# A change to a kernel

A Trainium2 kernel in raw Bass. Each change is traced through the code before it is run; then its result is given, and at the end why.

## The inputs

From the reference program:

~~~python
kernel_name = 'mk_perceiver_d2_seqx_r2_3ed189'
~~~

The reference program's inputs, by name, type and shape:

~~~text
x: float32 [8, 64, 512]
ctx_768: float32 [8, 1601, 384]
mask_BxS2_bk0: bool [8, 1601]
mask_BxS_bf1: bool [8, 64]
mask_BxS2_bf1: bool [8, 1601]
L0_xattn_ln_x_g: float32 [384]
L0_xattn_ln_x_b: float32 [384]
L0_xattn_ln_l_g: float32 [512]
L0_xattn_ln_l_b: float32 [512]
L0_xattn_qn_g: float32 [64]
L0_xattn_kn_g: float32 [64]
L0_xattn_Wq: float32 [512, 512]
L0_xattn_Wkv: float32 [1024, 384]
L0_xattn_Wlkv: float32 [1024, 512]
L0_xattn_Wo: float32 [512, 512]
L0_xattn_bo: float32 [512]
L0_attn_qkv_w: float32 [512, 1536]
L0_attn_qkv_b: float32 [1536]
L0_attn_out_w: float32 [512, 512]
L0_attn_out_b: float32 [512]
L0_ffn_Wg_s: float32 [1024, 512]
L0_ffn_Wu_s: float32 [1024, 512]
L0_ffn_Wd_s: float32 [512, 1024]
L0_ffn_Wg: float32 [8, 1024, 512]
L0_ffn_Wu: float32 [8, 1024, 512]
L0_ffn_Wd: float32 [8, 512, 1024]
L0_ffn_Wr: float32 [8, 512]
L0_ffn_rb: float32 [8]
L1_xattn_Wq: float32 [512, 128]
L1_xattn_Wk: float32 [384, 128]
L1_xattn_Wv: float32 [384, 512]
L1_xattn_W_film_in: float32 [512, 1024]
L1_xattn_b_film_in: float32 [1024]
L1_xattn_W_film_out: float32 [512, 1024]
L1_xattn_b_film_out: float32 [1024]
L1_xattn_g_norm_in: float32 [512]
L1_xattn_b_norm_in: float32 [512]
L1_xattn_g_norm_out: float32 [512]
L1_xattn_b_norm_out: float32 [512]
L1_xattn_g_ffn: float32 [512]
L1_xattn_b_ffn: float32 [512]
L1_xattn_W1: float32 [512, 2048]
L1_xattn_b1: float32 [2048]
L1_xattn_W2: float32 [2048, 512]
L1_xattn_b2: float32 [512]
L1_xattn_log_dt: float32 [512]
L1_xattn_A_re: float32 [512, 64]
L1_xattn_A_im: float32 [512, 64]
L1_xattn_C_re: float32 [512, 64]
L1_xattn_C_im: float32 [512, 64]
L1_xattn_D_skip: float32 [512]
L1_xattn_mod_gate: float32 []
L1_attn_wq: float32 [512, 512]
L1_attn_wk: float32 [512, 32]
L1_attn_wv: float32 [512, 32]
L1_attn_wo: float32 [512, 512]
L1_ffn_Wr: float32 [512, 8]
L1_ffn_W1: float32 [8, 512, 2048]
L1_ffn_W2: float32 [8, 2048, 512]
~~~

## The kernel

This version passes the check below. Parts that the changes do not touch are left out, as marked.

~~~python
from contextlib import ExitStack
import numpy as np
import concourse.bass as bass
from concourse import mybir
ALU = mybir.AluOpType
ACT = mybir.ActivationFunctionType
AXX = mybir.AxisListType.X
F32 = mybir.dt.float32
F32R = mybir.dt.float32r
BF16 = mybir.dt.bfloat16
U8 = mybir.dt.uint8
P = 128
NB, SEQ, D = 8, 64, 512
TOK = NB * SEQ
NT = TOK // P
KD = D // P
CTX, DC = 1601, 384
# ... lines 18 to 23 left out
MASKED = -1e30
FIRST = 1
class Steps:
    def __init__(self, eng, sem, base=0):
        self.eng, self.sem, self.n, self.base = eng, sem, 0, base
    def did(self, ins):
        ins.then_inc(self.sem, 1)
        self.n += 1
    def wait(self):
        self.eng.wait_ge(self.sem, self.base + self.n)
# ... lines 34 to 49 left out
class Stage:
# ... lines 51 to 60 left out
    def sb(self, name, shape, dt=F32):
        return self.ctx.enter_context(self.nc.sbuf_tensor(f"{self.name}_{name}", shape, dt))
    def ps(self, name, shape, dt=F32):
        return self.ctx.enter_context(self.nc.psum_tensor(f"{self.name}_{name}", shape, dt))
    def sem(self, name):
        self.sems.append(self.nc.alloc_semaphore(f"{self.name}_{name}"))
        return self.sems[-1]
# ... lines 68 to 76 left out
class Norm:
# ... lines 78 to 84 left out
        self.own, self.inverted = s.sem(f"{name}_own"), s.sem(f"{name}_inverted")
    def on_vector(self, dve, src, dst, turn=0):
# ... lines 87 to 93 left out
        dve.reciprocal(self.rstd[:], self.rstd[:]).then_inc(self.inverted, 1)
        dve.wait_ge(self.inverted, turn + 1)
        for t in range(n):
            dve.tensor_scalar(dst[:, t, :], src[:, t, :], self.mv[:, t, 0:1], self.rstd[:, t:t + 1],
                              ALU.subtract, ALU.mult).then_inc(self.normed, 1)
# ... lines 99 to 108 left out
def transpose_tokens(pe, turned_psum, src, ident, ready, filled, drained=None, n=NT):
    pe.wait_ge(*ready)
# ... lines 111 to 116 left out
def xattn0(g):
# ... lines 118 to 134 left out
    with Stage(nc, "a") as s:
# ... lines 136 to 170 left out
        top = s.sb("top", [P, 2, 2])
        shared_top = s.sb("shared_top", [P, 2, 2])
        total = s.sb("total", [P, 2, 2])
# ... lines 174 to 203 left out
        means_full, centred = s.sem("means_full"), s.sem("centred")
# ... lines 205 to 210 left out
        scores_full, scores_out = s.sem("scores_full"), s.sem("scores_out")
# ... lines 212 to 250 left out
        def _(sp):
# ... lines 252 to 282 left out
            sp.wait_ge(centred, KC)
# ... lines 284 to 297 left out
            sp.wait_ge(scores_full, NB * PAIRS)
# ... lines 299 to 311 left out
        def _(pool):
# ... lines 313 to 327 left out
            for b in range(NB):
# ... lines 329 to 332 left out
                pool.tensor_scalar(mask[:], mask8[:, b % 2, :], MASKED, -MASKED, ALU.mult, ALU.add).then_inc(mask_ready, 1)
                pool.wait_ge(mask_ready, b + 1)
                if b >= 1:
                    pool.wait_ge(scores_full, PAIRS * b)
# ... lines 337 to 341 left out
            pool.tensor_tensor(g.x[:], g.x[:], bo[:].unsqueeze(1).to_broadcast([P, NT, D]), ALU.add).then_inc(x_biased, 1)
        @block.vector
        def _(dve):
# ... lines 345 to 386 left out
            def take_scores(b, p):
# ... lines 388 to 390 left out
                dve.wait_ge(scores_full, n + 1)
                for h in range(2):
                    if n >= 2:
                        dve.wait_ge(turned_probs, 4 * (n - 2) + 3 + h)
                    dve.tensor_tensor_reduce(out=probs[:, n % 2 * 2 + h, :].rearrange("p (c n) -> p c n", c=2),
                                             in0=sc[h][:, :, 0:BANK], in1=mask[:].rearrange("p (c n) -> p c n", c=2),
                                             scale=1.0, scalar=3e38, op0=ALU.add, op1=ALU.min,
                                             accum_out=top[:, n % 2, h:h + 1]).then_inc(scores_out, 1)
# ... lines 399 to 430 left out
            def put_latent_v(t):
                dve.wait_ge(latent_v_full, t + 1)
                dve.wait_ge(v_bias_out, 1)
                dve.tensor_tensor(latent_v[:, t, :], head_bank(t), v_bias[:], ALU.subtract).then_inc(latent_v_out, 1)
# ... lines 435 to 448 left out
            for k in range(KC):
                dve.tensor_tensor(wk_centred[:, k, :], wk[:, k, :], sc[0][:, 1, :], ALU.subtract).then_inc(centred, 1)
# ... lines 451 to 490 left out
        def _(act):
# ... lines 492 to 501 left out
            def square(b, t):
# ... lines 503 to 511 left out
            def put_keys(b, t):
                n, m = CT * b + t, size(t)
                act.wait_ge(turned_keys, n + 1)
                act.activation(k_T[:, :, t * P:t * P + m], turned[t % 2][:, :, 0:m], ACT.Copy).then_inc(keys_out, 1)
# ... lines 516 to 520 left out
            def put_second(b, p, q):
# ... lines 522 to 525 left out
                act.activation(probs_place(2 * p + 1, q), probs_bank(1, q), ACT.Copy).then_inc(second_out, 1)
# ... lines 527 to 533 left out
            def put_back(n):
# ... lines 535 to 546 left out
                act.activation(mixed_T[:, n % 2, :, :], turned_mix, ACT.Copy).then_inc(back_out, 1)
# ... lines 548 to 559 left out
            def put_queries(n):
# ... lines 561 to 565 left out
                else:
                    act.activation(dst[:, :, t * P:(t + 1) * P], turned_bank(n), ACT.Copy).then_inc(q_out, 1)
            def put_v_bias():
                act.wait_ge(v_bias_full, 1)
                act.activation(v_bias[:], head_bank(0), ACT.Copy).then_inc(v_bias_out, 1)
                act.wait_ge(v_bias_full, 2)
                act.activation(v_bias_T[:], head_bank(1)[:, 0:4], ACT.Copy).then_inc(v_bias_out, 1)
# ... lines 573 to 651 left out
        def _(pe):
# ... lines 653 to 660 left out
            def project(b, t):
# ... lines 662 to 670 left out
                cols = slice(t % 2 * P, (t % 2 + 1) * P)
# ... lines 672 to 686 left out
            def scores(b, p):
# ... lines 688 to 696 left out
                for c in range(2):
                    for h in range(2):
                        r = slice(h * SEQ, (h + 1) * SEQ)
# ... lines 700 to 704 left out
                last.then_inc(scores_full, 1)
            def swap_tops(n):
                pe.wait_ge(scores_out, 2 * n + 2)
                side_free()
                pe.matmul(side[:, DC:DC + 2], swap[:], top[:, n % 2, :], start=True, stop=True).then_inc(swapped, 1)
                wrote["swaps"] += 1
            def add_totals(n):
                pe.wait_ge(exped, 2 * n + 2)
                side_free()
                pe.matmul(side[:, DC + 2:DC + 4], both[:], total[:, n % 2, :], start=True, stop=True
# ... lines 715 to 750 left out
            for k in range(KC):
                last = pe.matmul(sc[0][:, 0, :], bias[:, k:k + 1].to_broadcast([P, P]), wk[:, k, :], start=(k == 0),
# ... lines 753 to 759 left out
            pe.wait_ge(centred, KC)
# ... lines 761 to 789 left out
            def bias_of_values():
                pe.wait_ge(wv_early_in, 16)
                pe.wait_ge(heads_made, 2 * NT - 1)
                for k in range(KC):
                    last = pe.matmul(head_bank(0), bias[:, k:k + 1].to_broadcast([P, P]), wv_early[:, k, :],
# ... lines 795 to 812 left out
            def output_heads(p):
# ... lines 814 to 821 left out
                for k in range(KC):
                    for h in range(2):
                        at = (2 * p + h) * SEQ
                        pe.matmul(out[h], wv[:, k, at:at + SEQ], mixed_place(k, 2 * p + h), start=(k == 0), stop=False,
                                  skip_group_check=True)
                for odd in range(2):
                    r = slice(odd * SEQ, (odd + 1) * SEQ)
                    for b in range(odd, NB, 2):
                        for h in range(2):
                            at = slice((2 * p + h) * SEQ, (2 * p + h + 1) * SEQ)
                            last = pe.matmul(out[h][:, b * SEQ:(b + 1) * SEQ], latent_v[r, b // 2, at],
                                             latent_probs[r, b // 2, at], start=False, stop=(b == NB - 1),
                                             skip_group_check=True)
# ... lines 835 to 850 left out
            for b in range(NB):
# ... lines 852 to 891 left out
                scores(b, 0)
                some(4)
                swap_tops(n)
                for p in range(PAIRS):
                    if p + 1 < PAIRS:
                        scores(b, p + 1)
# ... lines 898 to 919 left out
                if p + 1 < PAIRS:
                    for t in range(3):
                        mix_tile(n + 1, t)
                turn_mix(n)
                if p + 1 < PAIRS:
                    for t in range(3, 7):
                        mix_tile(n + 1, t)
                output_heads(p)
                if p + 1 < PAIRS:
                    for t in range(7, CT):
                        mix_tile(n + 1, t)
                output_tokens(p)
def causal_attention(g, name, w_dram, n_k, rope, v_dram, v_cols, wo_dram, bias_dram, scale):
    nc, d = g.nc, g.dram
    H, HD = 16, 32
    NQK = 4 + n_k
    NPROJ = NQK * (2 if rope else 1)
    with Stage(nc, name) as s:
        w = s.sb("w", [P, KD, NPROJ * P])
# ... lines 939 to 952 stand in the diff
            half = s.sb("half", [P, TOK])
            cos = s.sb("cos", [P, TOK])
            sin = s.sb("sin", [P, TOK])
        else:
# ... lines 957 to 970 stand in the diff
        block = s.block()
        R_PROJ = NT
        R_V = R_PROJ + NPROJ
        R_TILE = R_V + NT
        R_Y = R_TILE + 4 * NT
        W_HALVES = 2
        SIDE_IN = 16 * (2 if rope else 3)
        @block.sync
        def _(sp):
            sp.dma_start(w[:, 0:KD // 2, :], d[w_dram][:, 0:KD // 2, :]).then_inc(qk_in, 16)
            if rope:
                sp.dma_start(cos[:], d["rope_cos"]).then_inc(side_in, 16)
                sp.dma_start(sin[:], d["rope_sin"]).then_inc(side_in, 16)
            else:
                sp.dma_start(bias[:], d[bias_dram + "_qk"]).then_inc(side_in, 16)
                sp.dma_start(bias_v[:], rows(d[bias_dram + "_v"])).then_inc(side_in, 16)
                sp.dma_start(bias_o[:], rows(d[bias_dram + "_o"])).then_inc(side_in, 16)
            sp.dma_start(wo[:], d[wo_dram]).then_inc(o_in, 16)
            sp.wait_ge(v_ready, 1)
            sp.dma_start(v_swapped[0:SEQ, :, :], v[SEQ:P, :, :]).then_inc(v_moved, 16)
# ... lines 991 to 1005 stand in the diff
                                   ALU.add).then_inc(biased, 1)
        @block.vector
        def _(dve):
            own = Steps(dve, dve_own)
            norm.on_vector(dve, g.x, g.hn)
            dve.wait_ge(side_in, SIDE_IN)
            if rope:
                for n in range(NQK):
                    u = R_PROJ + 2 * n
                    dve.wait_ge(ring_full, u + 1)
                    own.did(dve.tensor_tensor(qk_T[:, n, :], flat(ring[u % 4]), cos[:], ALU.mult))
                    own.wait()
                    dve.sem_inc(ring_out, 1)
                    dve.wait_ge(ring_full, u + 2)
                    own.did(dve.tensor_tensor(half[:], flat(ring[(u + 1) % 4]), sin[:], ALU.mult))
                    own.wait()
                    dve.sem_inc(ring_out, 1)
                    dve.tensor_tensor(qk_T[:, n, :], qk_T[:, n, :], half[:], ALU.add).then_inc(heads_ready, 1)
                    dve.wait_ge(heads_ready, n + 1)
            else:
                for n in range(NQK):
                    u = R_PROJ + n
                    dve.wait_ge(ring_full, u + 1)
# ... lines 1029 to 1035 stand in the diff
                if rope:
                    own.did(dve.tensor_copy(v[:, t, :], part))
                else:
# ... lines 1039 to 1073 stand in the diff
                dve.wait_ge(ring_full, R_Y + t + 1)
                dve.tensor_tensor(g.x[:, t, :], flat(ring[(R_Y + t) % 4]), g.x[:, t, :], ALU.add).then_inc(x_out, 1)
        @block.scalar
        def _(act):
            act.dma_start(w[:, KD // 2:KD, :], d[w_dram][:, KD // 2:KD, :]).then_inc(qk_in, 16)
            act.dma_start(wv[:], d[v_dram]).then_inc(v_in, 16)
            norm.on_scalar(act, g.eps[:])
            for t in range(NT):
                act.wait_ge(ring_full, t + 1)
# ... lines 1083 to 1089 stand in the diff
                if t + 1 < NT:
                    exponentiate(t + 1)
                if t >= 2:
                    act.wait_ge(ring_full, R_TILE + 4 * (t - 2) + 4)
                for j in range(2):
                    u = R_TILE + 4 * t + j
                    act.wait_ge(ring_full, u + 1)
                    act.activation(probs_T[:, t % 2, 4 * j:4 * j + 4, :], ring[u % 4][:],
                                   ACT.Copy).then_inc(ring_out, 1)
                u = R_TILE + 4 * t + 2
                act.wait_ge(ring_full, u + 2)
                for cp in range(2):
                    act.activation(o_T[:, cp::2, t * P:(t + 1) * P], ring[(u + cp) % 4][:, 0:2, :],
                                   ACT.Copy).then_inc(ring_out, 1)
        @block.tensor
        def _(pe):
            pe.wait_ge(norm.normed, NT)
            for t in range(NT):
                for k in range(KD):
                    last = pe.transpose(ring[t][:, k, :], g.hn[:, t, k * P:(k + 1) * P], g.ident[:])
                last.then_inc(ring_full, 1)
            pe.wait_ge(qk_in, 16 * W_HALVES)
            for n in range(NPROJ):
                u = R_PROJ + n
                pe.wait_ge(ring_out, max(u - 3, NT))
                col = (n // 2 + n % 2 * NQK) if rope else n
                for k in range(KD):
# ... lines 1117 to 1123 stand in the diff
                for k in range(KD):
# ... lines 1125 to 1136 stand in the diff
                        for b in range(2):
                            rows_b = slice(b * SEQ, b * SEQ + SEQ)
# ... lines 1139 to 1156 stand in the diff
                pe.wait_ge(ring_out, u)
                if t == 0:
                    pe.wait_ge(v_moved, 32)
                for half_c in range(2):
                    for i in range(4):
                        for b in range(2):
                            for cp in range(2):
                                h = (2 * half_c + cp) * 4 + i
                                at = slice(cp * SEQ, cp * SEQ + SEQ)
                                tok = slice(b * SEQ, b * SEQ + SEQ)
                                cols = slice(h * HD, (h + 1) * HD) if v_cols > HD else slice(0, HD)
                                values = v if cp == b else v_swapped
                                last = pe.matmul(ring[(u + cp) % 4][i * HD:(i + 1) * HD, half_c, tok],
                                                 values[at, t, cols], probs_T[at, t % 2, 2 * i + half_c, tok],
                                                 start=True, stop=True)
                last.then_inc(ring_full, 2)
            pe.wait_ge(ring_out, R_Y)
            for t in range(NT):
                pe.wait_ge(o_in, 16)
# ... lines 1176 to 1179 left out
                last.then_inc(ring_full, 1)
def flat(bank):
    return bank[:].rearrange("p k n -> p (k n)")
E_N = 8
TOP = 2
def choose(dve, own, probs, above, equal, before, rank, chosen):
    mine = probs[:].unsqueeze(3).to_broadcast([P, NT, E_N, E_N])
    other = probs[:].unsqueeze(2).to_broadcast([P, NT, E_N, E_N])
    own.did(dve.tensor_tensor(above[:], other, mine, ALU.is_gt))
    own.did(dve.tensor_tensor(equal[:], other, mine, ALU.is_equal))
    own.wait()
    flat_equal = equal[:].rearrange("p t e f -> p t (e f)")
    own.did(dve.tensor_tensor(flat_equal, flat_equal, before[:].unsqueeze(1).to_broadcast([P, NT, E_N * E_N]),
# ... lines 1193 to 1196 left out
    own.did(dve.tensor_reduce(rank[:], above[:], AXX, ALU.add))
# ... lines 1198 to 1202 left out
def shared_and_routed_experts(g):
# ... lines 1204 to 1223 left out
    for u, (t, c) in enumerate(order):
        for part in range(2):
            key = (owner(t), c, part)
            if key not in wide_of:
                wide_of[key] = len(wide_first)
# ... lines 1229 to 1231 left out
            wide_last[wide_of[key]] = u
        key = (owner(t), c)
        if key not in down_of:
            down_of[key] = len(down_first)
# ... lines 1236 to 1238 left out
        down_last[down_of[key]] = u
# ... lines 1240 to 1243 left out
    for u in range(UNITS + 2):
        if 1 <= u <= UNITS:
            uses.append(("hidden", u - 1))
# ... lines 1247 to 1250 left out
    with Stage(nc, "c") as s:
# ... lines 1252 to 1255 left out
        before = s.sb("before", [P, E_N * E_N])
# ... lines 1257 to 1279 left out
        hidden = s.sb("hidden", [P, 2, D])
# ... lines 1281 to 1283 left out
        picked = ss.tmp[:].rearrange("p a b -> p (a b)").rearrange("p (n d) -> p n d", d=D)
        gate_up = [s.ps(f"gate_up{i}", [P, D]) for i in range(4)]
        turn = [s.ps(f"turn{i}", [P, KD, P]) for i in range(2)]
        y = [s.ps(f"y{i}", [P, D]) for i in range(2)]
# ... lines 1288 to 1290 left out
        ones_made, zeroed, cleared = s.sem("ones_made"), s.sem("zeroed"), s.sem("cleared")
# ... lines 1292 to 1313 left out
        def _(sp):
# ... lines 1315 to 1318 left out
            sp.wait_ge(zeroed, 1)
            sp.dma_start(g.dispatch_dram.rearrange("(n p) d -> p n d", p=P),
                         y_rows[:, 0, :].unsqueeze(1).to_broadcast([P, ROUTED, D])).then_inc(cleared, 16)
# ... lines 1322 to 1360 left out
        def _(pool):
            pool.memset(y_rows[:, 0, :], 0.0).then_inc(zeroed, 1)
            pool.memset(ones[:], 1.0).then_inc(ones_made, 1)
            pool.wait_ge(ones_made, 1)
            pool.affine_select(out=lower[:], in_=ones[:], compare_op=ALU.is_ge, fill=0.0, base=-1, pattern=[[1, P]],
                               channel_multiplier=-1).then_inc(ones_made, 1)
# ... lines 1367 to 1376 left out
            for t in range(NT):
                for k in range(TOP):
                    pool.indirect_dma_start(out=picked[:, t * TOP + k, :], out_offset=None, in_=g.y_dram[:, :],
# ... lines 1380 to 1382 left out
        def _(dve):
            own = Steps(dve, dve_own)
            norm.on_vector(dve, g.x, g.hn)
            def choose_experts():
                dve.wait_ge(probs_ready, 1)
                choose(dve, own, probs, above, equal, before, chosen, weight[:])
                dve.sem_inc(chosen_ready, 1)
            def make_slots():
                dve.wait_ge(counted, 1)
                total = y[1][:, NT * E_N:2 * NT * E_N].rearrange("p (t e) -> p t e", t=NT)
# ... lines 1393 to 1395 left out
                for t in range(NT):
                    own.did(dve.tensor_tensor(count[:, t + 1, :], count[:, t, :], total[:, t, :], ALU.add))
# ... lines 1398 to 1406 left out
                dve.sem_inc(count_out, 1)
                pairs = above[:, 0, :, :]
                own.did(dve.tensor_tensor(pairs, before[:].rearrange("p (e f) -> p e f", e=E_N),
                                          over[:].unsqueeze(1).to_broadcast([P, E_N, E_N]), ALU.mult))
                own.wait()
                own.did(dve.tensor_reduce(over_before[:], pairs, AXX, ALU.add))
# ... lines 1413 to 1418 left out
                own.did(dve.scalar_tensor_tensor(out=moved, in0=place[:], scalar=P - 0.5,
                                                 in1=step[:].unsqueeze(1).to_broadcast([P, NT, E_N]), op0=ALU.is_gt,
                                                 op1=ALU.mult))
                own.did(dve.tensor_tensor(place[:], place[:], table[:, E_N:2 * E_N].unsqueeze(1)
                                          .to_broadcast([P, NT, E_N]), ALU.add))
# ... lines 1424 to 1428 left out
                own.did(dve.tensor_reduce(slot_f[:, 0, :], place[:], AXX, ALU.max))
                own.did(dve.tensor_reduce(slot_f[:, 1, :], place[:], AXX, ALU.add))
                own.wait()
                own.did(dve.tensor_tensor(slot_f[:, 1, :], slot_f[:, 1, :], slot_f[:, 0, :], ALU.subtract))
# ... lines 1433 to 1435 left out
                own.did(dve.tensor_tensor(later, over_end[0:1, :].unsqueeze(1).to_broadcast([1, OVER, E_N]),
                                          table[0:1, 2 * E_N:].rearrange("p (j e) -> p j e", j=OVER), ALU.is_le))
                own.wait()
                own.did(dve.tensor_reduce(expert_f[:], later, AXX, ALU.add))
# ... lines 1440 to 1442 left out
                dve.sem_inc(experts_ready, 1)
            def make_shares():
                for k in range(TOP):
                    mine = equal[:, :, k, :]
# ... lines 1447 to 1457 left out
            dve.tensor_tensor(probs[:], y[0][:, 0:NT * E_N].rearrange("p (t e) -> p t e", t=NT),
                              bias[:].unsqueeze(1).to_broadcast([P, NT, E_N]), ALU.add).then_inc(biased, 1)
            choose_experts()
            for u in range(UNITS + 2):
                if u < UNITS:
                    dve.wait_ge(silu_ready, u + 1)
                    dve.wait_ge(wide_done, u + 1)
                    if u >= 2:
                        dve.wait_ge(turn_full, use_of["hidden", u - 2] + 1)
# ... lines 1467 to 1487 left out
        def _(act):
            norm.on_scalar(act, g.eps[:])
            for t in range(NT):
                act.wait_ge(head_full, t + 1)
                act.activation(g.hT[:, :, t * P:(t + 1) * P],
                               gate_up[t][:].rearrange("p (k n) -> p k n", k=KD), ACT.Copy).then_inc(head_out, 1)
            def rows_turned(t):
# ... lines 1495 to 1498 left out
                act.activation(h_rows[:, t % 3], turn[n % 2][:], ACT.Copy).then_inc(rows_out, 1)
# ... lines 1500 to 1502 left out
            for u in range(UNITS + 2):
# ... lines 1504 to 1508 left out
                if 1 <= u <= UNITS:
# ... lines 1510 to 1513 left out
                    act.activation(hidden_T[:, (u - 1) % 2], turn[n % 2][:], ACT.Copy).then_inc(hidden_out, 1)
# ... lines 1515 to 1519 left out
                for t in range(FRONT, TILES - BACK):
                    if last_unit[t] + 2 == u:
# ... lines 1522 to 1525 left out
                        act.activation(y_rows[:, j % 2, :], y[t % 2][:], ACT.Copy).then_inc(y_copied, 1)
# ... lines 1527 to 1613 left out
def capacity_experts(g):
    nc, d = g.nc, g.dram
    F = 2048
    FC = F // P
    CAP = -(-TOK * TOP * 5 // (4 * E_N))
# ... lines 1619 to 1626 left out
    with Stage(nc, "f") as s:
# ... lines 1628 to 1630 left out
        before = s.sb("before", [P, E_N * E_N])
# ... lines 1632 to 1652 left out
        hidden = s.sb("hidden", [P, FC, CAP])
# ... lines 1654 to 1669 left out
        turned_full, turned_out, routed, centred = (s.sem("turned_full"), s.sem("turned_out"), s.sem("routed"),
                                                    s.sem("centred"))
# ... lines 1672 to 1677 left out
        ring_full, ring_out = s.sem("ring_full"), s.sem("ring_out")
# ... lines 1679 to 1685 left out
        def _(sp):
            def load_w1(n):
                if n >= CHUNKS:
                    e, c = divmod(n - CHUNKS, 2)
                    sp.wait_ge(ring_full, e * N_RING + W1_READ[c])
                sp.dma_start(w1[:, n % CHUNKS], d["L1_ffn_W1"][n // 2, n % 2]).then_inc(w1_in[n % CHUNKS], 16)
            def load_w2(n):
                if n >= CHUNKS:
                    e, c = divmod(n - CHUNKS, 2)
                    sp.wait_ge(ring_full, e * N_RING + W2_READ[c])
# ... lines 1696 to 1716 left out
        def _(pool):
# ... lines 1718 to 1721 left out
            pool.affine_select(out=earlier[:], in_=earlier[:], compare_op=ALU.is_gt, fill=0.0, base=0,
                               pattern=[[P, NT], [-1, TOK]], channel_multiplier=1).then_inc(pool_own, 1)
# ... lines 1724 to 1745 left out
        def _(dve):
# ... lines 1747 to 1754 left out
            dve.tensor_tensor(probs[:], logits, stat[:].unsqueeze(2).to_broadcast([P, NT, E_N]),
                              ALU.subtract).then_inc(centred, 1)
# ... lines 1757 to 1764 left out
            dve.sem_inc(gates_ready, 1)
            def place_tokens(e):
# ... lines 1767 to 1770 left out
                for t in range(NT):
                    mine = gate[:, t, e:e + 1]
# ... lines 1773 to 1784 left out
            def take_tokens(e):
# ... lines 1786 to 1794 left out
                dve.sem_inc(tokens_ready, 1)
# ... lines 1796 to 1801 left out
            def find_slots():
                mine = place[:].rearrange("p e t -> p t e")
# ... lines 1804 to 1835 left out
        def _(act):
            act.dma_start(numbers[:], d["token_numbers"]).then_inc(r_in, 16)
            norm.on_scalar(act, g.eps[:])
            for t in range(NT):
                act.wait_ge(turned_full, t + 1)
                act.activation(g.hT[:, :, t * P:(t + 1) * P], acc[t][:].rearrange("p (k n) -> p k n", k=KD),
                               ACT.Copy).then_inc(turned_out, 1)
            act.wait_ge(centred, 1)
            act.activation(probs[:], probs[:], ACT.Exp).then_inc(exped, 1)
            act.wait_ge(r_in, 80)
            act.activation(gate[:, :, E_N], numbers[:], ACT.Copy).then_inc(numbered, 1)
            act.wait_ge(pool_own, 1)
            act.dma_start(g.y_dram[0:1, :], zero[:]).then_inc(zero_stored, 16)
            for e in range(E_N):
                act.wait_ge(rows_full, e + 1)
                act.activation(gate_rows[:, e, :], acc[e % NT][:], ACT.Copy).then_inc(rows_out, 1)
            def put_hidden(e, n):
                lo, hi = TRIPLES[n]
                use = e * N_RING + n
                act.wait_ge(ring_full, use + 1)
                act.activation(hidden[:, lo:hi, :], ring[use % 3][:, 0:(hi - lo) * CAP]
                               .rearrange("p (m n) -> p m n", m=hi - lo), ACT.Relu).then_inc(ring_out, 1)
            def put_y_T(e, j):
                lo, hi = DOWN[j]
                use = e * N_RING + len(TRIPLES) + j
                act.wait_ge(ring_full, use + 1)
                if e >= 1:
                    act.wait_ge(y_full, 2 * e)
                act.activation(y_T[:, lo:hi, :], ring[use % 3][:, 0:(hi - lo) * CAP]
                               .rearrange("p (m n) -> p m n", m=hi - lo), ACT.Copy).then_inc(ring_out, 1)
# ... lines 1866 to 1889 left out
        def _(pe):
# ... lines 1891 to 1931 left out
            def wide(e, n):
# ... lines 1933 to 1936 left out
                if use >= 3:
                    pe.wait_ge(ring_out, use - 2)
# ... lines 1939 to 1947 left out
                last.then_inc(ring_full, 1)
            def down(e, j):
                lo, hi = DOWN[j]
                use = e * N_RING + len(TRIPLES) + j
                pe.wait_ge(ring_out, max(use - 2, e * N_RING + len(TRIPLES)))
# ... lines 1953 to 1961 left out
                last.then_inc(ring_full, 1)
            def turn_y(e):
                pe.wait_ge(ring_out, (e + 1) * N_RING)
# ... lines 1965 to 1992 left out
class StateSpace:
# ... lines 1994 to 2005 left out
        self.loaded, self.own = s.sem("ss_loaded"), s.sem("ss_own")
# ... lines 2007 to 2015 left out
    def steps_on_scalar(self, act):
        act.wait_ge(self.loaded, 96)
        act.activation(self.dt[:], self.dt[:], ACT.Exp).then_inc(self.dt_ready, 1)
    def waves_on_scalar(self, act):
        v = self.v
        act.wait_ge(self.phased, 1)
        act.activation(v["er"][:], v["ar"][:], ACT.Exp).then_inc(self.waved, 1)
        act.activation(v["rs"][:], v["rs"][:], ACT.Sin).then_inc(self.waved, 1)
        act.activation(v["rc"][:], v["rc"][:], ACT.Sin).then_inc(self.waved, 1)
    def on_vector(self, dve):
        dve.wait_ge(self.inverse_in, 1)
        dve.reciprocal(self.v["t2"][:], self.v["t2"][:]).then_inc(self.inverse_out, 1)
    def on_gpsimd(self, pool):
        v, inp, own = self.v, self.inp, Steps(pool, self.own)
# ... lines 2030 to 2052 left out
        pool.sem_inc(self.phased, 1)
# ... lines 2054 to 2056 left out
        pool.sem_inc(self.inverse_in, 1)
# ... lines 2058 to 2087 left out
        def square(c, wr, wi):
# ... lines 2089 to 2123 left out
def xattn1_context(g, c_T):
    nc, d = g.nc, g.dram
    HD, HEADS, ROUNDS = 32, 4, 4
# ... lines 2127 to 2130 left out
    KEEP = 3
    def size(t):
        return P if t < CFULL else CLAST
    with Stage(nc, "d2") as s:
# ... lines 2135 to 2146 left out
        scores = s.sb("scores", [P, KEEP, 2, CTX])
# ... lines 2148 to 2151 left out
        total = s.sb("total", [P, 2, 2])
# ... lines 2153 to 2167 left out
        scores_full, scores_out = s.sem("scores_full"), s.sem("scores_out")
        picked, exped, probs_ready = s.sem("picked"), s.sem("exped"), s.sem("probs_ready")
# ... lines 2170 to 2217 left out
        def _(pool):
# ... lines 2219 to 2224 left out
            def prepare(b):
                par = b % 2
                pool.wait_ge(mask_in[par], 32 * (b // 2 + 1))
                if b >= 2:
                    pool.wait_ge(scores_full, NC * (b - 1))
# ... lines 2230 to 2233 left out
            for b in range(NB):
                for r in range(2):
                    pool.wait_ge(exped, 2 * b + r + 1)
                    sc = scores[:, b % KEEP, r, :]
                    pool.tensor_tensor(sc, sc, left[:, r, :], ALU.subtract).then_inc(probs_ready, 1)
# ... lines 2239 to 2241 left out
        def _(dve):
            own = Steps(dve, dve_own)
            norm.on_vector(dve, g.x, g.hn)
            def pick(b, r, aside=lambda: None):
# ... lines 2246 to 2249 left out
                for n in range(ROUNDS):
# ... lines 2251 to 2260 left out
                    else:
                        ins.then_inc(picked, 1)
                    if n == 0:
                        aside()
            def invert(b):
                dve.wait_ge(exped, 2 * b + 2)
                dve.reciprocal(total[:, b % 2, :], total[:, b % 2, :]).then_inc(inverted, 1)
# ... lines 2268 to 2272 left out
        def _(act):
            own = Steps(act, act_own)
            def put_keys(b):
                for c, (lo, hi) in enumerate(CHUNKS):
                    act.wait_ge(keys_full, NC * b + c + 1)
                    if b >= 2 and c == 0:
                        act.wait_ge(scores_full, NC * (b - 1))
                    act.activation(k_T[:, b % 2, lo:hi], bank_of_keys(b, c)[:, 0:hi - lo], ACT.Copy).then_inc(keys_out, 1)
            def put_scores(b):
                if b >= KEEP:
                    act.wait_ge(mean_full, 2 * (b - KEEP) + 2)
                for c, (lo, hi) in enumerate(CHUNKS):
                    act.wait_ge(scores_full, NC * b + c + 1)
                    for r in range(2):
                        act.activation(scores[:, b % KEEP, r, lo:hi], bank_of_scores(b, c, r)[:, 0:hi - lo],
                                       ACT.Copy).then_inc(scores_out, 1)
            def exponentials(b, r):
                act.wait_ge(picked, 2 * b + r + 1)
                if b >= 2:
                    act.wait_ge(share_ready, 2 * (b - 1))
                top = neg_top[:, b % 2, r:r + 1]
# ... lines 2294 to 2301 left out
                act.sem_inc(exped, 1)
# ... lines 2303 to 2309 left out
            def put_mean(b):
# ... lines 2311 to 2313 left out
                act.activation(mean_T[:, 0:8, :], mean[0][:], ACT.Copy).then_inc(mean_out, 1)
                act.wait_ge(mean_full, 2 * b + 2)
                act.activation(mean_T[:, 8:CFULL, :], mean[1][:, 0:CFULL - 8, :], ACT.Copy).then_inc(mean_out, 1)
                act.activation(mean_T[0:CLAST, CFULL, :], mean[1][0:CLAST, CFULL - 8, :], ACT.Copy).then_inc(mean_out, 1)
            def put_mix(b):
# ... lines 2319 to 2321 left out
                act.activation(mixed[:], mix[:], ACT.Copy).then_inc(mix_out, 1)
                act.wait_ge(turned_full, b + 1)
                act.activation(c_T[:, :, b * SEQ:(b + 1) * SEQ], turned[:], ACT.Copy).then_inc(turned_out, 1)
            norm.on_scalar(act, g.eps[:])
            put_keys(0)
            for t in range(NT):
                act.wait_ge(h_full, t + 1)
                act.activation(g.hT[:, :, t * P:(t + 1) * P], mean[t % 2][:].rearrange("p (k u) n -> p k (u n)", k=KD),
                               ACT.Copy).then_inc(h_out, 1)
            act.wait_ge(pool_own, 2)
            act.wait_ge(q_full, 1)
            for h in range(HEADS):
                r = slice(h * HD, (h + 1) * HD)
                act.activation(q_diag[r, :, h % 2 * SEQ:(h % 2 + 1) * SEQ],
                               ks[0][r, :].rearrange("p (b q) -> p b q", b=NB), ACT.Copy).then_inc(q_out, 1)
# ... lines 2337 to 2351 left out
        def _(pe):
# ... lines 2353 to 2361 left out
            def score(b):
                pe.wait_ge(mask_ready, b + 1)
                for c, (lo, hi) in enumerate(CHUNKS):
# ... lines 2365 to 2375 left out
                    last.then_inc(scores_full, 1)
# ... lines 2377 to 2435 left out
def film_and_mlp(g, c_T):
    nc, d = g.nc, g.dram
    F = 2048
    FC = F // P
    with Stage(nc, "d3") as s:
# ... lines 2441 to 2457 left out
        hidden = s.sb("hidden", [P, FC, TOK])
# ... lines 2459 to 2467 left out
        masked, gates_ready = s.sem("masked"), s.sem("gates_ready")
        ring_full, ring_out = s.sem("ring_full"), s.sem("ring_out")
# ... lines 2470 to 2479 left out
        def _(sp):
# ... lines 2481 to 2490 left out
            for q in range(4):
                if q in (1, 3):
                    sp.wait_ge(ring_full, R_IN + 2 * KD if q == 1 else R_WIDE)
                sp.dma_start(w_down[q], d["L1_xattn_W2"][:, q * KD:(q + 1) * KD, :]).then_inc(down_in[q], 16)
        @block.vector
        def _(dve):
            own = Steps(dve, own_dve)
            dve.wait_ge(v_in, V_IN)
            for k in range(KC):
                dve.tensor_tensor(c_T[:, k, :], c_T[:, k, :], mask8[:], ALU.mult).then_inc(masked, 1)
# ... lines 2501 to 2689 left out
def constants(g):
    nc = g.nc
    with Stage(nc, "i") as s:
# ... lines 2693 to 2695 left out
        def _(pool):
# ... lines 2697 to 2702 left out
            pool.affine_select(out=g.ident[:], in_=g.ident[:], compare_op=ALU.not_equal, fill=1.0, base=0,
                               pattern=[[-1, P]], channel_multiplier=1).then_inc(made, 1)
# ... lines 2705 to 2817 left out
~~~

## The check

Each version is built for the chip and then run in the instruction-level simulator with its race detector on. The run must end, and the outputs must be finite and agree with the reference within bounds. A version can fail by a data race, a semaphore race, a deadlock, NaN or inf, wrong values, a read of memory that it has not written, or a refusal by the build. The simulator fills memory that was never written with NaN and refuses most reads of bytes that still belong to an earlier tile.

## Change 1, to the kernel above

~~~diff
--- before.py
+++ after.py
@@ -939,14 +939,16 @@
         wv = s.sb("wv", [P, KD, v_cols])
         wo = s.sb("wo", [P, KD, D])
         norm = Norm(s)
-        square = s.sb("square", [P, P])
-        causal = s.sb("causal", [P, SEQ])
+        picked = s.sb("picked", [P, 2, SEQ])
+        hidden = s.sb("hidden", [P, 2, SEQ])
+        pick_row = s.sb("pick_row", [P, 2, SEQ], BF16)
+        mask_row = s.sb("mask_row", [P, 2, SEQ], BF16)
         qk_T = s.sb("qk_T", [P, NQK, TOK])
         v = s.sb("v", [P, NT, v_cols])
         v_swapped = s.sb("v_swapped", [P, NT, v_cols])
-        scores = s.sb("scores", [P, 2, H, SEQ])
-        top = s.sb("top", [P, 2, H])
-        total = s.sb("total", [P, 2, H])
+        scores = s.sb("scores", [P, NT, H, SEQ])
+        top = s.sb("top", [P, NT, H])
+        total = s.sb("total", [P, NT, H])
         probs_T = s.sb("probs_T", [P, 2, 8, P])
         o_T = s.sb("o_T", [P, 4, TOK])
         if rope:
@@ -957,14 +959,14 @@
             bias = s.sb("bias", [P, NQK])
             bias_v = s.sb("bias_v", [P, v_cols])
             bias_o = s.sb("bias_o", [P, D])
-        bank = [s.ps(f"bank{i}", [P, 2, 4, SEQ]) for i in range(4)]
+        bank = s.ps("bank", [P, 4, 2, 4, SEQ])
         ring = [s.ps(f"ring{i}", [P, 4, P]) for i in range(4)]
         qk_in, v_in, o_in, side_in = s.sem("qk_in"), s.sem("v_in"), s.sem("o_in"), s.sem("side_in")
-        mask_made = s.sem("mask_made")
+        zeroed, mask_made, rows_made = s.sem("zeroed"), s.sem("mask_made"), s.sem("rows_made")
         ring_full, ring_out = s.sem("ring_full"), s.sem("ring_out")
         heads_ready = s.sem("heads_ready")
         v_ready, v_moved = s.sem("v_ready"), s.sem("v_moved")
-        scores_full, masked, centred = s.sem("scores_full"), s.sem("masked"), s.sem("centred")
+        scores_full, centred = s.sem("scores_full"), s.sem("centred")
         exped, probs_ready, probs_turned = s.sem("exped"), s.sem("probs_ready"), s.sem("probs_turned")
         o_full, o_out, biased, x_out = s.sem("o_full"), s.sem("o_out"), s.sem("biased"), s.sem("x_out")
         dve_own = s.sem("dve_own")
@@ -991,15 +993,19 @@
             sp.dma_start(v_swapped[SEQ:P, :, :], v[0:SEQ, :, :]).then_inc(v_moved, 16)
         @block.gpsimd
         def _(pool):
-            pool.memset(square[:], 0.0).then_inc(mask_made, 1)
-            pool.wait_ge(mask_made, 1)
-            pool.affine_select(out=square[:], in_=square[:], compare_op=ALU.is_ge, fill=MASKED, base=0,
-                               pattern=[[-1, P]], channel_multiplier=1).then_inc(mask_made, 1)
-            pool.wait_ge(mask_made, 2)
-            pool.tensor_copy(causal[0:SEQ, :], square[0:SEQ, 0:SEQ]).then_inc(mask_made, 1)
-            pool.tensor_copy(causal[SEQ:P, :], square[SEQ:P, SEQ:P]).then_inc(mask_made, 1)
+            pool.memset(picked[:], 0.0).then_inc(zeroed, 1)
+            pool.memset(hidden[:], 0.0).then_inc(zeroed, 1)
+            pool.wait_ge(zeroed, 2)
+            for i in range(4):
+                r = slice(HD * i, HD * i + HD)
+                pool.affine_select(out=picked[r], in_=picked[r], compare_op=ALU.not_equal, fill=1.0, base=0,
+                                   pattern=[[HD, 2], [-1, SEQ]], channel_multiplier=1).then_inc(mask_made, 1)
+                pool.affine_select(out=hidden[r], in_=hidden[r], compare_op=ALU.is_ge, fill=MASKED, base=0,
+                                   pattern=[[HD, 2], [-1, SEQ]], channel_multiplier=1).then_inc(mask_made, 1)
+            pool.wait_ge(mask_made, 8)
+            pool.tensor_scalar(pick_row[:], picked[:], 1.0, 0.0, ALU.mult, ALU.add).then_inc(rows_made, 1)
+            pool.tensor_scalar(mask_row[:], hidden[:], 1.0, 0.0, ALU.mult, ALU.add).then_inc(rows_made, 1)
             if not rope:
-                pool.wait_ge(mask_made, 4)
                 pool.wait_ge(norm.normed, NT)
                 pool.wait_ge(side_in, SIDE_IN)
                 pool.tensor_tensor(g.x[:], g.x[:], bias_o[:].unsqueeze(1).to_broadcast([P, NT, D]),
@@ -1029,7 +1035,7 @@
                     own.did(dve.tensor_scalar(qk_T[:, n, :], flat(ring[u % 4]), bias[:, n:n + 1], None, ALU.add))
                     own.wait()
                     dve.sem_inc(ring_out, 1)
-            for t in range(NT):
+            def put_values(t):
                 u = R_V + t
                 dve.wait_ge(ring_full, u + 1)
                 part = flat(ring[u % 4])[:, 0:v_cols]
@@ -1039,35 +1045,46 @@
                     own.did(dve.tensor_tensor(v[:, t, :], part, bias_v[:], ALU.add))
                 own.wait()
                 dve.sem_inc(ring_out, 1)
-            dve.sem_inc(v_ready, 1)
-            dve.wait_ge(mask_made, 4)
+                if t == NT - 1:
+                    dve.sem_inc(v_ready, 1)
             def centre(t):
-                if t >= 2:
-                    dve.wait_ge(ring_full, R_TILE + 4 * (t - 2) + 2)
                 dve.wait_ge(scores_full, t // 2 + 1)
-                for i in range(4):
-                    dve.tensor_tensor(scores[:, t % 2, 4 * i:4 * i + 4, :], bank[i][:, t % 2, :, :],
-                                      causal[:].unsqueeze(1).to_broadcast([P, 4, SEQ]), ALU.add).then_inc(masked, 1)
-                dve.wait_ge(masked, 4 * t + 4)
-                own.did(dve.tensor_reduce(top[:, t % 2, :], scores[:, t % 2, :, :], AXX, ALU.max))
-                own.wait()
-                dve.tensor_tensor(scores[:, t % 2, :, :], scores[:, t % 2, :, :],
-                                  top[:, t % 2, :].unsqueeze(2).to_broadcast([P, H, SEQ]),
-                                  ALU.subtract).then_inc(centred, 1)
+                mine = bank[:, :, t % 2, :, :]
+                own.did(dve.tensor_reduce(top[:, t, :].rearrange("p (i c) -> p i c", i=4), mine, AXX, ALU.max))
+                own.wait()
+                dve.tensor_tensor(scores[:, t, :, :].rearrange("p (i c) k -> p i c k", i=4), mine,
+                                  top[:, t, :].rearrange("p (i c) -> p i c", i=4).unsqueeze(3)
+                                  .to_broadcast([P, 4, 4, SEQ]), ALU.subtract).then_inc(centred, 1)
             def divide(t):
                 dve.wait_ge(exped, t + 1)
-                own.did(dve.tensor_reduce(total[:, t % 2, :], scores[:, t % 2, :, :], AXX, ALU.add))
-                own.wait()
-                own.did(dve.reciprocal(total[:, t % 2, :], total[:, t % 2, :]))
-                own.wait()
-                dve.tensor_tensor(scores[:, t % 2, :, :], scores[:, t % 2, :, :],
-                                  total[:, t % 2, :].unsqueeze(2).to_broadcast([P, H, SEQ]),
+                own.did(dve.tensor_reduce(total[:, t, :], scores[:, t, :, :], AXX, ALU.add))
+                own.wait()
+                own.did(dve.reciprocal(total[:, t, :], total[:, t, :]))
+                own.wait()
+                dve.tensor_tensor(scores[:, t, :, :], scores[:, t, :, :],
+                                  total[:, t, :].unsqueeze(2).to_broadcast([P, H, SEQ]),
                                   ALU.mult).then_inc(probs_ready, 1)
-            centre(0)
-            for t in range(NT):
-                if t + 1 < NT:
-                    centre(t + 1)
-                divide(t)
+            if rope:
+                for t in range(NT):
+                    put_values(t)
+                centre(0)
+                for t in range(NT):
+                    if t + 1 < NT:
+                        centre(t + 1)
+                    divide(t)
+            else:
+                centre(0)
+                centre(1)
+                divide(0)
+                put_values(0)
+                divide(1)
+                put_values(1)
+                centre(2)
+                put_values(2)
+                centre(3)
+                put_values(3)
+                divide(2)
+                divide(3)
             if not rope:
                 dve.wait_ge(biased, 1)
             for t in range(NT):
@@ -1083,7 +1100,7 @@
                 act.activation(g.hT[:, :, t * P:(t + 1) * P], ring[t % 4][:], ACT.Copy).then_inc(ring_out, 1)
             def exponentiate(t):
                 act.wait_ge(centred, t + 1)
-                act.activation(scores[:, t % 2, :, :], scores[:, t % 2, :, :], ACT.Exp,
+                act.activation(scores[:, t, :, :], scores[:, t, :, :], ACT.Exp,
                                scale=scale).then_inc(exped, 1)
             exponentiate(0)
             for t in range(NT):
@@ -1117,7 +1134,7 @@
                     last = pe.matmul(flat(ring[u % 4]), w[:, k, col * P:(col + 1) * P], g.hT[:, k, :],
                                      start=(k == 0), stop=(k == KD - 1))
                 last.then_inc(ring_full, 1)
-            for t in range(NT):
+            def values(t):
                 u = R_V + t
                 pe.wait_ge(ring_out, u - 3)
                 pe.wait_ge(v_in, 16)
@@ -1125,12 +1142,9 @@
                     last = pe.matmul(flat(ring[u % 4])[:, 0:v_cols], g.hT[:, k, t * P:(t + 1) * P], wv[:, k, :],
                                      start=(k == 0), stop=(k == KD - 1))
                 last.then_inc(ring_full, 1)
-            pe.wait_ge(ring_out, R_TILE)
-            if rope:
-                pe.wait_ge(heads_ready, NQK)
             def pair_scores(pair):
                 if pair >= 1:
-                    pe.wait_ge(masked, 8 * pair)
+                    pe.wait_ge(centred, 2 * pair)
                 for t in (2 * pair, 2 * pair + 1):
                     for c in range(4):
                         key = 4 + (c if n_k == 4 else 0)
@@ -1139,18 +1153,44 @@
                             tok = slice(t * P + b * SEQ, t * P + b * SEQ + SEQ)
                             for i in range(4):
                                 r = slice(HD * i, HD * i + HD)
-                                last = pe.matmul(bank[i][rows_b, t % 2, c, :], qk_T[r, c, tok], qk_T[r, key, tok],
-                                                 start=True, stop=True)
+                                pe.matmul(bank[rows_b, i, t % 2, c, :], qk_T[r, c, tok], qk_T[r, key, tok],
+                                          start=True, stop=False, skip_group_check=True)
+                for h in range(2):
+                    for b in range(2):
+                        for i in range(4):
+                            r = slice(HD * i, HD * i + HD)
+                            last = pe.matmul(bank[b * SEQ:b * SEQ + SEQ, i].rearrange("p t c k -> p (t c) k"),
+                                             pick_row[r, h, :], mask_row[r, h, :].unsqueeze(1)
+                                             .to_broadcast([HD, 8, SEQ]), start=False, stop=(h == 1),
+                                             skip_group_check=True)
                 last.then_inc(scores_full, 1)
-            pair_scores(0)
-            pair_scores(1)
+            def ready():
+                if rope:
+                    pe.wait_ge(heads_ready, NQK)
+                else:
+                    pe.wait_ge(ring_out, R_V)
+                pe.wait_ge(rows_made, 2)
+            if rope:
+                for t in range(NT):
+                    values(t)
+                ready()
+                pair_scores(0)
+                pair_scores(1)
+            else:
+                ready()
+                pair_scores(0)
+                values(0)
+                values(1)
+                pair_scores(1)
+                values(2)
+                values(3)
             for t in range(NT):
                 pe.wait_ge(probs_ready, t + 1)
                 for j in range(2):
                     u = R_TILE + 4 * t + j
                     pe.wait_ge(ring_out, u - 3)
                     for m in range(4):
-                        pair = scores[:, t % 2, 8 * j + 2 * m:8 * j + 2 * m + 2, :]
+                        pair = scores[:, t, 8 * j + 2 * m:8 * j + 2 * m + 2, :]
                         last = pe.transpose(ring[u % 4][:, m, :], pair.rearrange("p h k -> p (h k)"), g.ident[:])
                     last.then_inc(ring_full, 1)
                 u = R_TILE + 4 * t + 2
~~~

### Trace

1. Diff hunks in order.
 - SBUF: `square` and `causal` go. `picked`, `hidden` [P,2,64] fp32 and `pick_row`, `mask_row` bf16 come. `scores`, `top`, `total` go from 2 slots to NT = 4.
 - PSUM and semaphores: four `bank{i}` become one `bank` [P,4,2,4,64]. `zeroed` and `rows_made` are added, `masked` is dropped.
 - Pool: per-32-row `affine_select`, then two bf16 conversions.
 - Vector: `put_values(t)` becomes a function, `centre` reads PSUM directly, and rope and non-rope get different orders.
 - Scalar: slot `t` instead of `t % 2`.
 - Tensor: `values(t)` becomes a function, `pe.wait_ge(ring_out, R_TILE)` is removed, the mask is added by matmul, and `ready()` and two orders appear.

2. SBUF growth. `scores` goes from 8192 to 16384 bytes per partition. The small tiles add about 1.5 KiB and remove 768 bytes. The total cannot be formed from the printed lines, and no verdict is drawn from it.

3. PSUM size. `bank` takes 4·2·4·64·4 = 8192 bytes, four banks, and `bank[:, i]` is 2048 bytes, exactly one bank. The ring has four more, so eight in all, which fits.

4. Mask building on Pool. With base 0 and channel multiplier 1 in each 32-row slice, `picked[p,h,j]` is 1 where p + 32h = j, and `hidden[p,h,k]` is MASKED where k > p + 32h. Two memsets raise `zeroed` to 2 before the selects. Eight selects raise `mask_made` to 8, and two conversions raise `rows_made` to 2. PE waits for that in `ready()`. The product `pick_row[r,h]`ᵀ · `mask_row[r,h]` gives row q its causal row, and the sum over h covers q = 0..63. -1e30 is within bf16 range. The algebra is right.

5. Row tiles. Row group i always writes bank i, in scores and in mask alike, so no two row tiles share a bank. The b halves are different column quadrants. That closes the PE collision question.

6. Does the mask accumulate onto the scores? For one bank i and one half b, eight matmuls run with `start=True`, over t%2 = 0,1 and c = 0..3, each on 64 columns. The Trainium skill's PSUM page states that such a matmul clears the written-bits of the whole 2 KiB bank on its quadrants. After the eighth (t%2 = 1, c = 3), only its own 64 columns have the bit set. Then the h = 0 mask matmul covers 512 columns with `start=False`. It adds on those last 64 and overwrites the other 448 with the mask. h = 1 then adds to all. Seven of eight score blocks are lost, and softmax there is uniform over allowed keys. This is finite and wrong, seen at the final comparison.

7. Vector reads of `bank`. `tensor_reduce` and `tensor_tensor` each have one PSUM input, fp32, with three free dimensions; `top` is in SBUF. `own.wait()` stands between the write and the read of `top`. `pair_scores(1)` waits `centred` ≥ 2, after `centre(0)` and `centre(1)` have read everything. The dropped `masked` wait is thus replaced.

8. Reuse of `scores`. Each t has its own slot, so the dropped `if t >= 2` wait in `centre` is not needed. `probs_T` still has two slots, and the scalar engine's `act.wait_ge(ring_full, R_TILE + 4 * (t - 2) + 4)` remains.

9. Deadlock in the non-rope order. `ready()` needs `ring_out` ≥ R_V, which comes from 4 ACT copies and NQK bias adds. `values(0..3)` need R_V-3..R_V, already there. `centre(0)`, `centre(1)` follow pair 0, then `divide(0)` needs `exped` 1 and `divide(1)` needs `exped` 2, both issued by ACT before its ring copies. `v_ready` follows `put_values(3)`, before `divide(2)`. Tile 0's output waits `v_moved` 32, reachable. No cycle.

10. What went with the removed `pe.wait_ge(ring_out, R_TILE)`? `ring_out` has two incrementing engines: Vector, in its reads of the projections and in `put_values`, and ACT in its ring copies. The old wait made all Vector increments precede the first transpose, hence precede any ACT increment of the tile phase.
 - Rope: Vector does all four `put_values` before `centre(0)`, and PE's `probs_ready` ≥ 1 comes after that. The order is kept.
 - Non-rope: Vector does `divide(0)`, `put_values(0)`, `divide(1)`, `put_values(1)`. `probs_ready` = 1 precedes every `put_values`.

11. Tile 0 by hand, non-rope, with R_TILE = R_V + 4.
 - j = 0: u = R_V+4, PE waits `ring_out` ≥ R_V+1. Only `put_values(0)` can be the first such increment. PE transposes into the ring slot of value 0 and raises `ring_full` to R_TILE+1.
 - ACT, past `act.wait_ge(ring_full, u + 1)`, copies and does `.then_inc(ring_out, 1)`.
 - j = 1: u = R_V+5, PE waits `ring_out` ≥ R_V+2, meant for `put_values(1)`. The value R_V+2 can also be `put_values(0)` plus ACT's copy of j = 0.
 Does anything order ACT's copy after `put_values(1)`? From its exponentials on, ACT waits before that copy only on `ring_full` and, earlier, on `centred`. PE waits only on `probs_ready` ≥ 1 and the count. `probs_ready` 2 comes only with t = 1. Nothing orders them. PE could then overwrite `ring[(R_V+1) % 4]` while Vector's `put_values(1)` has still to read it.

12. Later waits. Tile 0's output wait `ring_out` ≥ R_TILE+2 needs all four value reads and both copies, since ACT can have given only two by then; it is unambiguous. The fault is the j = 1 wait.

13. Weighing. Two faults stand. The lost scores come out as a final mismatch. The ambiguous count on `ring_out` lies in the non-rope order: the wait for R_V+2 can be met by increments of two unordered engines, whatever the timing, and the detector judges it while the program runs, before outputs are compared. The associated overwrite of value 1's slot is only possible, and stands behind that same wait. How many calls use the non-rope branch is not in the printed lines, but the branch exists for a call with biases. The forecast is a semaphore race, with wrong values as the nearest alternative.

Verdict before the run: it fails with a semaphore race (chance of passing: 4 in 100).

### Result

The version failed with a semaphore race.

~~~text
SemaphoreRace: Activation (I-7932) increments semaphore 113:b_ring_out from 15 to 16 and is not ordered after PE (I-8219)'s wait for it >= 14, which can be met by DVE (I-7874) (incremented it to 14) and also by this update: on hardware the wait may pass after either.
~~~

## Trying a fix

Step 11 found it: `b_ring_out` >= 14 is tile 0's `j = 1` wait, meant for `put_values(1)`; Activation's increment from 15 to 16 is the unordered ring copy. PE must wait for all value reads before tile 0. Step 6's `start=True` loss is mended too.

~~~diff
--- before.py
+++ after.py
@@ -1146,4 +1146,12 @@
                 if pair >= 1:
                     pe.wait_ge(centred, 2 * pair)
+                for h in range(2):
+                    for b in range(2):
+                        for i in range(4):
+                            r = slice(HD * i, HD * i + HD)
+                            pe.matmul(bank[b * SEQ:b * SEQ + SEQ, i].rearrange("p t c k -> p (t c) k"),
+                                      pick_row[r, h, :], mask_row[r, h, :].unsqueeze(1)
+                                      .to_broadcast([HD, 8, SEQ]), start=(h == 0), stop=False,
+                                      skip_group_check=True)
                 for t in (2 * pair, 2 * pair + 1):
                     for c in range(4):
@@ -1154,14 +1162,7 @@
                             for i in range(4):
                                 r = slice(HD * i, HD * i + HD)
-                                pe.matmul(bank[rows_b, i, t % 2, c, :], qk_T[r, c, tok], qk_T[r, key, tok],
-                                          start=True, stop=False, skip_group_check=True)
-                for h in range(2):
-                    for b in range(2):
-                        for i in range(4):
-                            r = slice(HD * i, HD * i + HD)
-                            last = pe.matmul(bank[b * SEQ:b * SEQ + SEQ, i].rearrange("p t c k -> p (t c) k"),
-                                             pick_row[r, h, :], mask_row[r, h, :].unsqueeze(1)
-                                             .to_broadcast([HD, 8, SEQ]), start=False, stop=(h == 1),
-                                             skip_group_check=True)
+                                last = pe.matmul(bank[rows_b, i, t % 2, c, :], qk_T[r, c, tok], qk_T[r, key, tok],
+                                                 start=False, stop=(t % 2 == 1 and c == 3),
+                                                 skip_group_check=True)
                 last.then_inc(scores_full, 1)
             def ready():
@@ -1185,4 +1186,5 @@
                 values(2)
                 values(3)
+                pe.wait_ge(ring_out, R_TILE)
             for t in range(NT):
                 pe.wait_ge(probs_ready, t + 1)
~~~

The wait for `R_TILE` counts every value read before Activation can add a tile copy. No cycle arises: `put_values(3)` needs `exped` 2 and `scores_full` 2, both reachable without tile 0. The h = 0 mask matmul now opens all 512 columns of each bank half, so h = 1 and the scores add to set bits. Masked sums stay near -1e30. The remaining risk is a fault in the rest of the change that the race hid. Chance of passing: 85 in 100.

The patched version passed the check.

The pass confirms that no unordered increment can meet the wait now. The mask hunk had no run of its own, and the patched version was not run on a chip. The patch orders more than needed: against "PE must wait for all value reads", a wait for `R_V + 2` before j = 0 would do. It gives up the overlap of tile 0's transposes with `put_values(2)` and `put_values(3)`. The added wait stands in the `else` branch, so rope does not run it; there `probs_ready` gives the order.

## Why change 1 failed

Where every increment is 1, as on `ring_out`, a wait for a count not yet known to be reached is safe from an increment that it did not count only if that increment is ordered after the wait, or after the increments it counted. The report from the detector gives the first part of this: a wait that can be met by one increment and also by another instead, which is not ordered after the wait, is a race. Before the change, `pe.wait_ge(ring_out, R_TILE)` stood ahead of the tile loop and counted every increment by Vector.

By the code a chip could be harmed (not run): slots 13 and 17 are both `ring[1]`, so PE could overwrite value 1 while DVE still has to read it.

The trace in hindsight. The forecast was right. Step 11 decided it: its question whether anything orders the copy is settled by the message; the overwrite of the slot is not run.

Step 2's "about 1.5 KiB" leaves out 256 bytes from `top` and `total`: the tiles add 1792 bytes.

Step 4 counts partitions from the start of each slice in `affine_select`. The patched version keeps those lines and its outputs agree with the reference, which bears that reading out in the simulator.

The second fault, in step 6, was not put to the test: the failing run ended before the outputs were compared. The patched version does not have it: the mask matmuls come first with `start=(h == 0)` over the whole bank, and the scores follow with `start=False`.

To carry over. When a change removes a wait that separated two engines' increments of one counting semaphore, recount each later wait on it and ask whether the other engine's increment can stand in for the one meant.
